# A change to a kernel

A Trainium2 kernel in raw Bass. Each change is traced through the code before it is run; then its result is given, and at the end why.

## The inputs

From the reference program:

~~~python
kernel_name = 'mk_flamingo_gated_d1_seqx_r4_7e94e8'
~~~

The reference program's inputs, by name, type and shape:

~~~text
x: float32 [4, 512, 512]
ctx_1024: float32 [4, 512, 256]
g_xattn: float32 [1]
g_ffn: float32 [1]
L0_xattn_Wq: float32 [128, 256]
L0_xattn_bq: float32 [128]
L0_xattn_Wk: float32 [128, 256]
L0_xattn_bk: float32 [128]
L0_ffn_gate_w: float32 [1408, 512]
L0_ffn_up_w: float32 [1408, 512]
L0_ffn_down_w: float32 [512, 1408]
L0_ffn_gate_s: float32 [1408]
L0_ffn_up_s: float32 [1408]
L0_ffn_down_s: float32 [512]
~~~

## The kernel

This version passes the check below. Parts that the changes do not touch are left out, as marked.

~~~python
import concourse.bass as bass
from concourse import mybir
from concourse.alu_op_type import AluOpType as ALU
from contextlib import ExitStack
P = 128
B, S, C, D, F = 4, 512, 256, 128, 1408
T = S // P
CT = C // P
NU = F // P
UW = 2 * T * P + S
EPS = 1e-5
HI, LO = 0, 1
Q, K = 0, 1
GATE, UP = 0, 1
WARM_UP = 8
DMA = 16
RAW = 2
CTX = 3
AHEAD = 3
EVENTS = [("unit", 1), ("unit", 2), ("unit", 3), ("unit", 4), ("unit", 5), ("turn", (0, 1)),
          ("unit", 6), ("turn", (2,)), ("unit", 7), ("turn", (3,)), ("unit", 8), ("unit", 9), ("unit", 10),
          ("unit", NU)]
LAST_EVENTS = [e for e in EVENTS if e[0] == "unit" and e[1] < NU]
NE = len(EVENTS)
NTURN = sum(e[0] == "turn" for e in EVENTS)
STATS_AFTER, NORM_AFTER, SHIFT_AFTER = 2, 4, 7
FLAG_BATCH, FLAG_TURN = 1, (2,)
def flamingo_kernel(nc, x, xT, ctxT, wqk, consts, wu, down_s, out):
    f32, f32r, i32 = mybir.dt.float32, mybir.dt.float32r, mybir.dt.int32
    ACT = mybir.ActivationFunctionType
    AX = mybir.AxisListType
    ds = bass.ds
    with ExitStack() as stack:
        def sb(name, shape, dt=f32):
            return stack.enter_context(nc.sbuf_tensor(name, shape, dt))
        def sem(name):
            return stack.enter_context(nc.semaphore(name))
        X = sb("X", [P, B * T, S])
        Whi = sb("Whi", [P, NU, UW], f32r)
        wraw = sb("wraw", [P, RAW, UW])
        actT = sb("actT", [P, 2, 2, T, S], f32r)
        mixT = sb("mixT", [P, 2, T, S], f32r)
        work = sb("work", [P, T, S])
        xraw = sb("xraw", [P, T, S])
        xn = sb("xn", [P, T, S])
        craw = sb("craw", [P, CTX, CT, S])
        dsb = sb("dsb", [P, S])
        ident = sb("ident", [P, P])
        ones = sb("ones", [P, 1])
        half = sb("half", [P, T])
# ... lines 51 to 65 left out
        rinv = sb("rinv", [P, T])
# ... lines 67 to 70 left out
        csp = [late[:, q * 2048:(q + 1) * 2048].rearrange("p (a c s) -> p a c s", a=2, c=CT) for q in range(2)]
# ... lines 72 to 78 left out
        scaled = xraw
        wlo = actT[:, 1, LO, :, :].rearrange("p k s -> p (k s)")
        def fl(ap):
            return ap.bitcast(f32)
        sc = stack.enter_context(nc.psum_tensor("sc", [P, T, S], f32))
        slot = stack.enter_context(nc.psum_tensor("slot", [P, T, S], f32))
        wqk_in, small_in, xt_in, dsb_in = (sem(n) for n in ("wqk_in", "small_in", "xt_in", "dsb_in"))
        ctx_in = [sem(f"ctx_in{b}") for b in range(B)]
        ctx0_half_in, ctx0_half_hi, ctx0_half_lo = (sem(n) for n in ("ctx0_half_in", "ctx0_half_hi", "ctx0_half_lo"))
# ... lines 88 to 91 left out
        wqk_hi, wqk_lo, ctx_hi = sem("wqk_hi"), sem("wqk_lo"), sem("ctx_hi")
        ctx_lo = [sem(f"ctx_lo{b}") for b in range(B)]
        proj_done, qk_hi, qk_lo = sem("proj_done"), sem("qk_hi"), sem("qk_lo")
        score_done, max_ready, exp_done, inv_ready, attn_ready = (sem(n) for n in (
            "score_done", "max_ready", "exp_done", "inv_ready", "attn_ready"))
        turned, turned_hi, turned_lo = sem("turned"), sem("turned_hi"), sem("turned_lo")
        xt_hi, xt_lo = sem("xt_hi"), sem("xt_lo")
        stats_raw, stats_ready, var_ready, rstd_ready, s1_ready, scale_ready = (sem(n) for n in (
            "stats_raw", "stats_ready", "var_ready", "rstd_ready", "s1_ready", "scale_ready"))
        mix_done, shifted, x1_added = sem("mix_done"), sem("shifted"), sem("x1_added")
        w_hi, w_checked, odd_summed, odd_total, flag_ready, dsb_ready = (sem(n) for n in (
            "w_hi", "w_checked", "odd_summed", "odd_total", "flag_ready", "dsb_ready"))
        stats2_raw, stats2_ready, var2_ready, rstd2_ready, shift2_ready, normed = (sem(n) for n in (
            "stats2_raw", "stats2_ready", "var2_ready", "rstd2_ready", "shift2_ready", "normed"))
        turned2, first_hi, first_lo = sem("turned2"), sem("first_hi"), sem("first_lo")
        slot_ready, slot_free, silu_done, hid_hi, hid_lo, next_hi = (sem(n) for n in (
            "slot_ready", "slot_free", "silu_done", "hid_hi", "hid_lo", "next_hi"))
        bank_done, out_free, y_ready, y_last, y_out = (sem(n) for n in (
            "bank_done", "out_free", "y_ready", "y_last", "y_out"))
        g_raw, g_wlo, g_stats, g_agg, g_var, g_rstd, g_norm, g_turned, g_thi, g_tlo = (sem(n) for n in (
            "g_raw", "g_wlo", "g_stats", "g_agg", "g_var", "g_rstd", "g_norm", "g_turned", "g_thi", "g_tlo"))
        g_gu, g_silu, g_hid, g_hhi, g_hlo, g_down, g_scaled, g_added, g_out = (sem(n) for n in (
            "g_gu", "g_silu", "g_hid", "g_hhi", "g_hlo", "g_down", "g_scaled", "g_added", "g_out"))
        block = stack.enter_context(nc.Block())
        def by_weights(eng, general, fast):
            eng.wait_ge(flag_ready, 1)
            some = eng.value_load(flag[0:1, 0:1], min_val=0, max_val=1)
            with eng.If(some > 0):
                general()
            with eng.Else():
                fast()
        def events(b):
            for j, (kind, what) in enumerate(LAST_EVENTS if b == B - 1 else EVENTS):
                yield kind, what, b * NE + 1 + j, (1 + j) % 2
        def proj_out(b, m):
            return sc[:, m, :] if b == B - 1 else slot[:, (2, 0, 2)[b] + m, :]
        def gate_up_weight(i, m, k):
            return Whi[:, i, (m * T + k) * P:(m * T + k + 1) * P]
        def down_weight(i):
            return Whi[:, i, 2 * T * P:UW]
        @block.sync
        def _(sp):
            def load_weights(u):
                if u >= RAW:
                    sp.wait_ge(w_checked, u - RAW + 1)
                sp.dma_start(wraw[:, u % RAW, :], wu[u]).then_inc(w_in[u % RAW], DMA)
            def load_xt(b):
                if b > 0:
                    sp.wait_ge(xt_lo, b * T)
                sp.dma_start(xraw[:, :, :].rearrange("p k l -> p (k l)"), xT[b]).then_inc(xt_in, DMA)
            def load_x(b):
                sp.dma_start(X[:, b * T:(b + 1) * T, :].rearrange("p t n -> p (t n)"), x[b]).then_inc(x_in[b], DMA)
            def load_context(b):
                if b == CTX:
                    sp.wait_ge(ctx_lo[0], 1)
                sp.dma_start(craw[:, b % CTX, :, :].rearrange("p c s -> p (c s)"), ctxT[b]).then_inc(ctx_in[b], DMA)
            sp.dma_start(wqraw, wqk).then_inc(wqk_in, DMA)
            sp.dma_start(small[:, :], consts).then_inc(small_in, DMA)
            load_context(1)
            load_context(2)
            load_xt(0)
            load_x(0)
            load_context(3)
            load_x(1)
            sp.dma_start(dsb[:, :], down_s.partition_broadcast(P)).then_inc(dsb_in, DMA)
            load_xt(1)
            load_weights(0)
            load_weights(1)
            load_x(2)
            load_x(3)
            load_xt(2)
            load_xt(3)
            for u in range(2, NU):
                load_weights(u)
            for b in range(B - 1):
                sp.wait_ge(y_ready, (b + 1) * T)
                sp.dma_start(out[b], scaled[:, :, :].rearrange("p t n -> p (t n)")).then_inc(y_out, DMA)
            def last_out():
                b = B - 1
                for t, done, count in ((0, y_ready, b * T + 1), (1, y_last, 1), (2, y_ready, b * T + 2), (3, y_last, 2)):
                    sp.wait_ge(done, count)
                    sp.dma_start(out[b][:, t * S:(t + 1) * S], scaled[:, t, :]).then_inc(y_out, DMA)
            def general():
                last_out()
                sp.wait_ge(y_out, (B - 1 + T) * DMA)
                with sp.Fori(0, B) as b:
                    for i in range(NU):
                        if i == 0:
                            sp.wait_ge(g_norm, b + 1)
                        else:
                            sp.wait_ge(g_wlo, b * NU + i)
                        sp.dma_start(wraw[:, 0, :], wu[i]).then_inc(g_raw, DMA)
                    sp.wait_ge(g_added, b + 1)
                    sp.dma_start(out[ds(b, 1)].rearrange("o p f -> (o p) f"),
                                 scaled[:, :, :].rearrange("p t n -> p (t n)")).then_inc(g_out, DMA)
                sp.wait_ge(g_out, B * DMA)
            def fast():
                last_out()
                sp.wait_ge(y_out, (B - 1 + T) * DMA)
            by_weights(sp, general, fast)
        @block.tensor
        def _(pe):
            MM = nc.tensor.matmul
            def project(b):
                w, ctx = wqs, csp[b % 2]
                if b == 0:
                    pe.wait_ge(ctx0_half_hi, 1)
                else:
                    pe.wait_ge(ctx_hi, b + 1)
                if b == 2:
                    pe.wait_ge(qk_lo, 2)
                if b == B - 1:
                    pe.wait_ge(exp_done, T + 2)
                for m in (Q, K):
                    steps = [(HI, HI, 0), (LO, HI, 0), (HI, HI, 1), (LO, HI, 1), (HI, LO, 0), (HI, LO, 1)]
                    for n, (wp, cp, c) in enumerate(steps):
                        if b == 0 and m == Q and (wp, n) == (LO, 1):
                            pe.wait_ge(wqk_lo, 1)
                        if b == 0 and m == Q and n == 2:
                            pe.wait_ge(ctx_hi, 1)
                        if b == 0 and m == Q and n == 4:
                            pe.wait_ge(ctx0_half_lo, 1)
                        if m == Q and n == (5 if b == 0 else 4):
                            pe.wait_ge(ctx_lo[b], 1)
                        last = MM(proj_out(b, m), w[:, wp, m, c, :], ctx[:, cp, c, :],
                                  start=(n == 0), stop=(n == len(steps) - 1))
                    last.then_inc(proj_done, 1)
            def scores(b):
                qk = qks[b % 2]
# ... lines 221 to 224 left out
                for t in range(T):
# ... lines 226 to 229 left out
                    MM(sc[:, t, :], qk[:, LO, Q, q], qk[:, HI, K, :], start=False, stop=False)
                    MM(sc[:, t, :], qk[:, HI, Q, q], qk[:, LO, K, :], start=False, stop=True).then_inc(score_done, 1)
            def turn(bank, src, k):
                for t in range(T):
                    last = nc.tensor.transpose(bank[:, t * P:(t + 1) * P], src[:, t, k * P:(k + 1) * P], ident[:, :])
                return last
            def turn_attention(b, h):
                pe.wait_ge(attn_ready, (b + 1) * T)
                if b == 0:
                    pe.wait_ge(qk_lo, 4 + 2 * h)
                else:
                    pe.wait_ge(x1_added, (b - 1) * T + 2 * h + 2)
                turn(slot[:, 2 * h, :], work, 2 * h)
                turn(slot[:, 2 * h + 1, :], work, 2 * h + 1).then_inc(turned, 1)
            def mix(b, t):
                if t == 0:
                    pe.wait_ge(turned_lo, 2 * b + 1)
                pe.wait_ge(xt_lo, b * T + t + 1)
                steps = [s for h in range(2) for s in
                         [(k, xp, HI) for k in (2 * h, 2 * h + 1) for xp in (HI, LO)] +
                         [(k, HI, LO) for k in (2 * h, 2 * h + 1)]]
                for n, (k, xp, ap) in enumerate(steps):
                    if t == 0 and n == 6:
                        pe.wait_ge(turned_hi, 2 * b + 2)
                    if t == 0 and n == 10:
                        pe.wait_ge(turned_lo, 2 * b + 2)
                    last = MM(slot[:, t, :], actT[:, 0, xp, k, t * P:(t + 1) * P], mixT[:, ap, k, :],
                              start=(n == 0), stop=(n == len(steps) - 1))
                last.then_inc(mix_done, 1)
            def gate_up(b, i, s):
                pe.wait_ge(w_hi, i % NU + 1)
                buf = (b + 1 + i // NU) % 2
                for m in (GATE, UP):
                    for k in range(T):
                        for ap in (HI, LO):
                            last = MM(sc[:, 2 * s + m, :], gate_up_weight(i % NU, m, k), actT[:, buf, ap, k, :],
                                      start=(k == 0 and ap == HI), stop=(k == T - 1 and ap == LO))
                last.then_inc(slot_ready, 1)
            def down_step(i, t, hp):
                return MM(slot[:, t, :], mixT[:, hp, i % T, t * P:(t + 1) * P], down_weight(i),
                          start=(i == 0 and hp == HI), stop=(i == NU - 1 and hp == LO))
            def down(b, i):
                pe.wait_ge(hid_lo, b * NU + i + 1)
                for t in range(T):
                    if i == 0 and b == 0:
                        pe.wait_ge(x1_added, (B - 1) * T + t + 1)
                    if i == 0 and b > 0:
                        pe.wait_ge(out_free, (b - 1) * T + t + 1)
                    for hp in (HI, LO):
                        last = down_step(i, t, hp)
                    if i == NU - 1:
                        last.then_inc(bank_done, 1)
            def downs_after(b, i):
                if b < B - 1 or i < NU - 3:
                    return [i - 1]
                return {NU - 3: [], NU - 2: [], NU - 1: [NU - 4, NU - 3]}[i]
            def last_downs(b):
                pe.wait_ge(hid_lo, (b + 1) * NU)
                for t in range(T):
                    for i in (NU - 2, NU - 1):
                        for hp in (HI, LO):
                            last = down_step(i, t, hp)
                    last.then_inc(bank_done, 1)
            pe.wait_ge(ident_ready, 2)
            for n in range(WARM_UP):
                MM(sc[:, 0, 0:P], ident[:, :], ident[:, :], start=True, stop=True)
            pe.wait_ge(wqk_hi, 1)
            project(0)
# ... lines 298 to 300 left out
            for b in range(B):
                turn_attention(b, 0)
                if b < B - 1:
                    scores(b + 1)
                else:
                    pe.wait_ge(first_hi, 2)
                    pe.wait_ge(first_lo, 2)
                    gate_up(0, 0, 0)
                turn_attention(b, 1)
                mix(b, 0)
                mix(b, 1)
                if b == 0:
                    project(3)
                mix(b, 2)
                if b == 2:
                    pe.wait_ge(exp_done, B * T)
                    pe.wait_ge(normed, T)
                    for k in range(T):
                        last = turn(sc[:, k, :], xn, k)
                        if k % 2:
                            last.then_inc(turned2, 1)
                mix(b, 3)
            for b in range(B):
                for kind, what, e, s in events(b):
                    if e >= 2:
                        pe.wait_ge(slot_free, e - 1)
                    if kind == "unit":
                        if what == NU:
# ... lines 329 to 332 left out
                    else:
                        for n, k in enumerate(what):
                            if k == 0:
                                pe.wait_ge(normed, (b + 2) * T)
                            last = turn(sc[:, 2 * s + n, :], xn, k)
                        last.then_inc(slot_ready, 1)
                        if b == FLAG_BATCH and what == FLAG_TURN:
                            pe.wait_ge(odd_summed, 1)
                            MM(sc[0:1, 2 * s + 1, 0:1], oddp[:, 0:1], ones[:, 0:1], start=True, stop=True).then_inc(odd_total, 1)
            last_downs(B - 1)
            def general():
                with pe.Fori(0, B) as b:
                    pe.wait_ge(g_norm, b + 1)
                    for k in range(T):
                        last = turn(sc[:, k, :], xn, k)
                    last.then_inc(g_turned, 1)
                    pe.wait_ge(g_tlo, b + 1)
                    for i in range(NU):
                        pe.wait_ge(g_wlo, b * NU + i + 1)
                        for m in (GATE, UP):
                            for k in range(T):
                                low = wlo_part(m, k)
                                MM(sc[:, m, :], gate_up_weight(i, m, k), actT[:, 0, HI, k, :], start=(k == 0), stop=False)
                                MM(sc[:, m, :], gate_up_weight(i, m, k), actT[:, 0, LO, k, :], start=False, stop=False)
                                last = MM(sc[:, m, :], low, actT[:, 0, HI, k, :], start=False, stop=(k == T - 1))
                        last.then_inc(g_gu, 1)
                        pe.wait_ge(g_hlo, b * NU + i + 1)
                        for t in range(T):
                            h = slice(t * P, (t + 1) * P)
                            MM(slot[:, t, :], mixT[:, HI, 0, h], down_weight(i), start=(i == 0), stop=False)
                            MM(slot[:, t, :], mixT[:, LO, 0, h], down_weight(i), start=False, stop=False)
                            last = MM(slot[:, t, :], mixT[:, HI, 0, h], wlo[:, 2 * T * P:UW], start=False, stop=(i == NU - 1))
                        last.then_inc(g_down, 1)
            def wlo_part(m, k):
                return wlo[:, (m * T + k) * P:(m * T + k + 1) * P]
            def fast():
                pe.nop()
            by_weights(pe, general, fast)
        @block.scalar
        def _(act):
            A = nc.scalar.activation
            def context_hi(b):
                act.wait_ge(ctx_in[b], DMA)
                if b > 1:
                    act.wait_ge(proj_done, 2 * (b - 1))
                A(csp[b % 2][:, HI, :, :], craw[:, b % CTX, :, :], ACT.Copy).then_inc(ctx_hi, 1)
            def project_hi(b, m):
                act.wait_ge(proj_done, 2 * b + m + 1)
                if b > 1:
                    act.wait_ge(score_done, (b - 1) * T)
                A(qks[b % 2][:, HI, m, :], proj_out(b, m), ACT.Identity, bias=bias[:, m:m + 1]).then_inc(qk_hi, 1)
            def exp(b, t):
                act.wait_ge(max_ready, b * T + t + 1)
                A(work[:, t, :], sc[:, t, :], ACT.Exp, bias=nmax[:, t:t + 1],
                  accum_out=rsum[:, t:t + 1]).then_inc(exp_done, 1)
            def divide(b, t):
                act.wait_ge(inv_ready, b * T + t + 1)
                A(work[:, t, :], work[:, t, :], ACT.Copy, scale=rinv[:, t:t + 1]).then_inc(attn_ready, 1)
            def turned_hi_half(b, h):
                k = 2 * h
                act.wait_ge(turned, 2 * b + h + 1)
                A(mixT[:, HI, k:k + 2, :], slot[:, k:k + 2, :], ACT.Copy).then_inc(turned_hi, 1)
            def x_hi(b, t):
                if t == 0:
                    act.wait_ge(xt_in, (b + 1) * DMA)
                if b > 0:
                    act.wait_ge(mix_done, (b - 1) * T + t + 1)
                cols = slice(t * P, (t + 1) * P)
                A(actT[:, 0, HI, :, cols], xraw[:, :, cols], ACT.Copy).then_inc(xt_hi, 1)
            def weights_hi(u):
                act.wait_ge(w_in[u % RAW], (u // RAW + 1) * DMA)
                A(Whi[:, u, :], wraw[:, u % RAW, :], ACT.Copy).then_inc(w_hi, 1)
            def norm(b):
                act.wait_ge(shift2_ready, b + 1)
                if b == 1:
                    act.wait_ge(turned2, 2)
                for t in range(T):
                    A(xn[:, t, :], X[:, b * T + t, :], ACT.Identity, bias=nb2[:, t:t + 1], scale=rs2[:, t:t + 1]).then_inc(normed, 1)
            def shift(b, t):
                act.wait_ge(scale_ready, b + 1)
                act.wait_ge(normed, b * T + t + 1)
                row = X[:, b * T + t, :]
                A(row, row, ACT.Identity, bias=nb[:, b * T + t:b * T + t + 1]).then_inc(shifted, 1)
            for c in range(CT):
                act.dma_start(craw[:, 0, c, :], ctxT[0][:, c * S:(c + 1) * S]).then_inc((ctx0_half_in, ctx_in[0])[c], DMA)
            act.wait_ge(wqk_in, DMA)
            A(wqs[:, HI, :, :, :].rearrange("p m c d -> p (m c d)"), wqraw, ACT.Copy).then_inc(wqk_hi, 1)
            for c in range(CT):
                act.wait_ge((ctx0_half_in, ctx_in[0])[c], DMA)
                A(csp[0][:, HI, c, :], craw[:, 0, c, :], ACT.Copy).then_inc((ctx0_half_hi, ctx_hi)[c], 1)
            context_hi(1)
            act.wait_ge(small_in, DMA)
            project_hi(0, Q)
            project_hi(0, K)
            A(tg[:, :], g2, ACT.Tanh).then_inc(tanh_ready, 1)
            context_hi(2)
            project_hi(1, Q)
            project_hi(1, K)
            for t in range(T):
                exp(0, t)
            project_hi(2, Q)
            x_hi(0, 0)
            project_hi(2, K)
            x_hi(0, 1)
            for b in range(B - 1):
                turned_hi_half(b, 0)
                if b == 0:
# ... lines 440 to 466 left out
            def silu(e, u, s):
                act.wait_ge(slot_ready, e + 1)
                A(silu_out[:, s, :], sc[:, 2 * s + GATE, :], ACT.Silu, scale=usc[:, GATE, u % NU:u % NU + 1]).then_inc(silu_done, 1)
            def hidden_hi(e, u, n):
                act.wait_ge(slot_free, e + 1)
                A(mixT[:, HI, (u % NU) % T, :], hid[:, n % 2, :], ACT.Copy).then_inc(hid_hi, 1)
# ... lines 473 to 493 left out
            def general():
                with act.Fori(0, B) as b:
                    act.wait_ge(g_turned, b + 1)
                    A(actT[:, 0, HI, :, :], sc[:, :, :], ACT.Copy).then_inc(g_thi, 1)
                    for i in range(NU):
                        act.wait_ge(g_gu, b * NU + i + 1)
                        A(silu_out[:, 0, :], sc[:, GATE, :], ACT.Silu, scale=usc[:, GATE, i:i + 1]).then_inc(g_silu, 1)
                        act.wait_ge(g_hid, b * NU + i + 1)
                        A(mixT[:, HI, 0, :], hid[:, 0, :], ACT.Copy).then_inc(g_hhi, 1)
            def fast():
                act.nop()
            by_weights(act, general, fast)
        @block.vector
        def _(dve):
            V = nc.vector
            def context_lo(b):
                dve.wait_ge(ctx_hi, b + 1)
                V.tensor_tensor(csp[b][:, LO, :, :], craw[:, b, :, :], fl(csp[b][:, HI, :, :]),
                                ALU.subtract).then_inc(ctx_lo[b], 1)
            def project_lo(b, m):
                dve.wait_ge(qk_hi, 2 * b + m + 1)
                V.scalar_tensor_tensor(out=qks[b % 2][:, LO, m, :], in0=proj_out(b, m), scalar=bias[:, m:m + 1],
                                       in1=fl(qks[b % 2][:, HI, m, :]), op0=ALU.add, op1=ALU.subtract).then_inc(qk_lo, 1)
            def row_max(b, t):
                dve.wait_ge(score_done, b * T + t + 1)
                V.tensor_reduce(nmax[:, t:t + 1], sc[:, t, :], AX.X, ALU.max, negate=True).then_inc(max_ready, 1)
            def inverse_sums(b, t, n):
                dve.wait_ge(exp_done, b * T + t + n)
                V.reciprocal(rinv[:, t:t + n], rsum[:, t:t + n]).then_inc(inv_ready, n)
            def row_stats(b, tiles):
                dve.wait_ge(x_in[b], DMA)
                for t in tiles:
                    V.bn_stats(st[:, t, :], X[:, b * T + t, :]).then_inc(stats_raw, 1)
            def mean_scale(b):
                dve.wait_ge(stats_raw, (b + 1) * T)
                for t in range(T):
                    V.bn_aggr(mv[:, t, :], st[:, t, :]).then_inc(stats_ready, 1)
                dve.wait_ge(stats_ready, (b + 1) * T)
                V.tensor_scalar(ve[:, :], mv[:, :, 1], EPS, None, ALU.add).then_inc(var_ready, 1)
            def mix_scale(b):
                dve.wait_ge(tanh_ready, 1)
                dve.wait_ge(rstd_ready, b + 1)
                r = slice(b * T, (b + 1) * T)
                V.tensor_scalar(s1[:, r], rs[:, :], tg[:, 0:1], None, ALU.mult).then_inc(s1_ready, 1)
                dve.wait_ge(s1_ready, b + 1)
                V.scalar_tensor_tensor(out=nb[:, r], in0=mv[:, :, 0], scalar=-1.0, in1=s1[:, r],
                                       op0=ALU.mult, op1=ALU.mult).then_inc(scale_ready, 1)
            def turned_lo_half(b, h):
                k = 2 * h
                dve.wait_ge(turned_hi, 2 * b + h + 1)
                V.tensor_tensor(mixT[:, LO, k:k + 2, :], slot[:, k:k + 2, :], fl(mixT[:, HI, k:k + 2, :]),
                                ALU.subtract).then_inc(turned_lo, 1)
            def x1(b, t):
                dve.wait_ge(mix_done, b * T + t + 1)
                row = X[:, b * T + t, :]
                V.scalar_tensor_tensor(out=row, in0=slot[:, t, :], scalar=s1[:, b * T + t:b * T + t + 1],
                                       in1=row, op0=ALU.mult, op1=ALU.add).then_inc(x1_added, 1)
            def row_stats2(b):
                dve.wait_ge(x1_added, (b + 1) * T)
                for t in range(T):
                    V.bn_stats(st2[:, t, :], X[:, b * T + t, :]).then_inc(stats2_raw, 1)
            def variance2(b):
                dve.wait_ge(stats2_raw, (b + 1) * T)
                for t in range(T):
                    V.bn_aggr(mv2[:, t, :], st2[:, t, :]).then_inc(stats2_ready, 1)
                dve.wait_ge(stats2_ready, (b + 1) * T)
                V.tensor_scalar(ve2[:, :], mv2[:, :, 1], EPS, None, ALU.add).then_inc(var2_ready, 1)
            def shift2(b):
                dve.wait_ge(rstd2_ready, b + 1)
                V.scalar_tensor_tensor(out=nb2[:, :], in0=mv2[:, :, 0], scalar=-1.0, in1=rs2[:, :],
                                       op0=ALU.mult, op1=ALU.mult).then_inc(shift2_ready, 1)
            def weights_check(u):
                dve.wait_ge(w_hi, u + 1)
                V.scalar_tensor_tensor(out=wraw[:, u % RAW, :], in0=wraw[:, u % RAW, :], scalar=1.0, in1=fl(Whi[:, u, :]),
                                       op0=ALU.mult, op1=ALU.not_equal, accum_out=odd[:, u:u + 1]).then_inc(w_checked, 1)
            dve.wait_ge(wqk_hi, 1)
            V.tensor_tensor(wqs[:, LO, :, :, :].rearrange("p m c d -> p (m c d)"), wqraw,
                            fl(wqs[:, HI, :, :, :].rearrange("p m c d -> p (m c d)")), ALU.subtract).then_inc(wqk_lo, 1)
            for c in range(CT):
                dve.wait_ge((ctx0_half_hi, ctx_hi)[c], 1)
                V.tensor_tensor(csp[0][:, LO, c, :], craw[:, 0, c, :], fl(csp[0][:, HI, c, :]),
                                ALU.subtract).then_inc((ctx0_half_lo, ctx_lo[0])[c], 1)
            context_lo(1)
            dve.wait_ge(small_in, DMA)
            project_lo(0, Q)
            project_lo(0, K)
            project_lo(1, Q)
            for t in range(T):
                row_max(0, t)
            project_lo(1, K)
            for t in range(T):
                inverse_sums(0, t, 1)
                dve.wait_ge(inv_ready, t + 1)
                V.tensor_scalar(work[:, t, :], work[:, t, :], rinv[:, t:t + 1], None, ALU.mult).then_inc(attn_ready, 1)
            project_lo(2, Q)
            project_lo(2, K)
            row_stats(0, range(T))
            mean_scale(0)
            for b in range(B - 1):
                turned_lo_half(b, 0)
                for t in range(T):
                    row_max(b + 1, t)
                turned_lo_half(b, 1)
                if b == 0:
                    mix_scale(0)
                row_stats(b + 1, (0,))
                x1(b, 0)
                inverse_sums(b + 1, 0, 2)
                row_stats(b + 1, (1,))
                inverse_sums(b + 1, 2, 2)
                row_stats(b + 1, (2, 3))
                x1(b, 1)
                mean_scale(b + 1)
                if b == 0:
                    project_lo(3, Q)
                    project_lo(3, K)
                if b == 1:
                    row_stats2(0)
                x1(b, 2)
# ... lines 613 to 615 left out
                if b == 2:
                    for h in range(2):
                        dve.wait_ge(first_hi, h + 1)
                        V.tensor_tensor(actT[:, 1, LO, 2 * h:2 * h + 2, :], sc[:, 2 * h:2 * h + 2, :],
                                        fl(actT[:, 1, HI, 2 * h:2 * h + 2, :]), ALU.subtract).then_inc(first_lo, 1)
                x1(b, 3)
                if b == 1:
# ... lines 623 to 628 left out
            weights_check(0)
            dve.wait_ge(dsb_in, DMA)
            V.tensor_scalar(dsb[:, :], dsb[:, :], tg[:, 1:2], None, ALU.mult).then_inc(dsb_ready, 1)
            def hidden(e, u, s, n):
                dve.wait_ge(silu_done, n + 1)
                V.scalar_tensor_tensor(out=hid[:, n % 2, :], in0=sc[:, 2 * s + UP, :], scalar=usc[:, UP, u % NU:u % NU + 1],
                                       in1=silu_out[:, s, :], op0=ALU.mult, op1=ALU.mult).then_inc(slot_free, 1)
            def hidden_lo(u, n):
                dve.wait_ge(hid_hi, n + 1)
                V.tensor_tensor(mixT[:, LO, (u % NU) % T, :], hid[:, n % 2, :], fl(mixT[:, HI, (u % NU) % T, :]),
                                ALU.subtract).then_inc(hid_lo, 1)
# ... lines 640 to 648 left out
            for b in range(B):
                last = b == B - 1
                turns = 0
                for kind, what, e, s in events(b):
# ... lines 653 to 669 left out
                    else:
                        turns += 1
                        if b == FLAG_BATCH and what == FLAG_TURN:
                            dve.wait_ge(odd_total, 1)
                            V.tensor_scalar(flag[:, :], sc[0:1, 2 * s + 1, 0:1], 0.0, None, ALU.is_gt).then_inc(flag_ready, 1)
                        dve.wait_ge(next_hi, b * NTURN + turns)
                        k, n = what[0], len(what)
                        V.tensor_tensor(actT[:, b % 2, LO, k:k + n, :], sc[:, 2 * s:2 * s + n, :],
                                        fl(actT[:, b % 2, HI, k:k + n, :]), ALU.subtract).then_inc(slot_free, 1)
                if b == 0:
                    dve.wait_ge(dsb_ready, 1)
                else:
                    dve.wait_ge(y_out, b * DMA)
                for t in range(T):
                    dve.wait_ge(bank_done, b * T + t + 1)
                    V.tensor_tensor(scaled[:, t, :], slot[:, t, :], dsb[:, :], ALU.mult).then_inc(out_free, 1)
                    if last and t % 2:
                        dve.wait_ge(out_free, b * T + t + 1)
                        dve.wait_ge(shifted, b * T + t + 1)
                        V.tensor_tensor(scaled[:, t, :], X[:, b * T + t, :], scaled[:, t, :], ALU.add).then_inc(y_last, 1)
            def general():
                dve.wait_ge(y_out, (B - 1 + T) * DMA)
                with dve.Fori(0, B) as b:
                    for t in range(T):
                        V.bn_stats(st2[:, t, :], Xrow(b, t)).then_inc(g_stats, 1)
                    dve.wait_ge(g_stats, b * T + T)
                    V.memset(ve2[:, :], 0.0)
                    for t in range(T):
                        V.bn_aggr(mv2[:, t, :], st2[:, t, :]).then_inc(g_agg, 1)
                    dve.wait_ge(g_agg, b * T + T)
                    V.tensor_scalar(ve2[:, :], mv2[:, :, 1], EPS, None, ALU.add).then_inc(g_var, 1)
                    dve.wait_ge(g_rstd, b + 1)
                    for t in range(T):
                        last = V.tensor_scalar(xn[:, t, :], Xrow(b, t), mv2[:, t, 0:1], rs2[:, t:t + 1], ALU.subtract, ALU.mult)
                    last.then_inc(g_norm, 1)
                    dve.wait_ge(g_thi, b + 1)
                    V.tensor_tensor(actT[:, 0, LO, :, :], sc[:, :, :], fl(actT[:, 0, HI, :, :]), ALU.subtract).then_inc(g_tlo, 1)
                    for i in range(NU):
                        dve.wait_ge(g_silu, b * NU + i + 1)
                        V.scalar_tensor_tensor(out=hid[:, 0, :], in0=sc[:, UP, :], scalar=usc[:, UP, i:i + 1],
                                               in1=silu_out[:, 0, :], op0=ALU.mult, op1=ALU.mult).then_inc(g_hid, 1)
                        dve.wait_ge(g_hhi, b * NU + i + 1)
                        V.tensor_tensor(mixT[:, LO, 0, :], hid[:, 0, :], fl(mixT[:, HI, 0, :]), ALU.subtract).then_inc(g_hlo, 1)
                    dve.wait_ge(g_down, b * NU + NU)
                    for t in range(T):
                        V.tensor_tensor(scaled[:, t, :], slot[:, t, :], dsb[:, :], ALU.mult).then_inc(g_scaled, 1)
                    dve.wait_ge(g_scaled, b * T + T)
                    for t in range(T):
                        last = V.tensor_tensor(scaled[:, t, :], Xrow(b, t), scaled[:, t, :], ALU.add)
                    last.then_inc(g_added, 1)
                    dve.wait_ge(g_out, b * DMA + DMA)
            def Xrow(b, t):
                return X[:, :, :].rearrange("p t n -> p (t n)")[:, ds(b * (T * S) + t * S, S)]
            def fast():
                dve.nop()
            by_weights(dve, general, fast)
        @block.gpsimd
        def _(pool):
            G = nc.gpsimd
            G.memset(half[:, :], -0.5).then_inc(const_set, 1)
            G.memset(ones[:, :], 1.0).then_inc(ident_ready, 1)
            G.memset(ident[:, :], 1.0).then_inc(ident_set, 1)
            pool.wait_ge(ident_set, 1)
            G.affine_select(out=ident[:, :], in_=ident[:, :], compare_op=ALU.is_equal, fill=0.0, base=0,
                            pattern=[[-1, P]], channel_multiplier=1).then_inc(ident_ready, 1)
            pool.wait_ge(const_set, 1)
            def x_lo(b, t):
                pool.wait_ge(xt_hi, b * T + t + 1)
                cols = slice(t * P, (t + 1) * P)
                G.tensor_tensor(actT[:, 0, LO, :, cols], xraw[:, :, cols], fl(actT[:, 0, HI, :, cols]),
                                ALU.subtract).then_inc(xt_lo, 1)
            def context_lo(b):
                pool.wait_ge(ctx_hi, b + 1)
                G.tensor_tensor(csp[b % 2][:, LO, :, :], craw[:, b % CTX, :, :], fl(csp[b % 2][:, HI, :, :]),
                                ALU.subtract).then_inc(ctx_lo[b], 1)
            def rstd(b):
                pool.wait_ge(var_ready, b + 1)
                G.tensor_tensor(rs[:, :], ve[:, :], half[:, :], ALU.pow).then_inc(rstd_ready, 1)
            def rstd2(b):
                pool.wait_ge(var2_ready, b + 1)
                G.tensor_tensor(rs2[:, :], ve2[:, :], half[:, :], ALU.pow).then_inc(rstd2_ready, 1)
            context_lo(2)
            x_lo(0, 0)
            x_lo(0, 1)
            rstd(0)
            x_lo(0, 2)
            x_lo(0, 3)
            context_lo(3)
            for b in range(B - 1):
                x_lo(b + 1, 0)
                rstd(b + 1)
                x_lo(b + 1, 1)
                x_lo(b + 1, 2)
                if b == 1:
                    rstd2(0)
                x_lo(b + 1, 3)
            rstd2(1)
            for b in range(B):
                if 0 < b < B - 1:
                    rstd2(b + 1)
                for t in range(T) if b < B - 1 else (0, 2):
                    pool.wait_ge(out_free, b * T + t + 1)
                    pool.wait_ge(shifted, b * T + t + 1)
                    G.tensor_tensor(scaled[:, t, :], X[:, b * T + t, :], scaled[:, t, :], ALU.add).then_inc(y_ready, 1)
            def general():
                with pool.Fori(0, B) as b:
                    pool.wait_ge(g_var, b + 1)
                    G.tensor_tensor(rs2[:, :], ve2[:, :], half[:, :], ALU.pow).then_inc(g_rstd, 1)
                    for i in range(NU):
                        pool.wait_ge(g_raw, b * (NU * DMA) + (i + 1) * DMA)
                        if i == 0:
                            pool.wait_ge(g_tlo, b + 1)
                        else:
                            pool.wait_ge(g_down, b * NU + i)
                        G.tensor_tensor(wlo[:, 0:UW], wraw[:, 0, :], fl(Whi[:, i, :]), ALU.subtract).then_inc(g_wlo, 1)
            def fast():
                pool.nop()
            by_weights(pool, general, fast)
def kernel(**inputs):
# ... lines 789 to 791 left out
    a = {k: np.asarray(v) for k, v in inputs.items()}
    def rows(w, tiles):
        return w.reshape(w.shape[0], tiles, P, -1).transpose(0, 2, 1, 3).reshape(w.shape[0], P, -1)
    def by_unit(w):
        return w.T.reshape(T, P, NU, P).transpose(2, 1, 0, 3).reshape(NU, P, T * P)
# ... lines 797 to 811 left out
    args = [nc.dram_tensor(k, v.shape, mybir.dt.from_np(v.dtype), kind="ExternalInput").ap() for k, v in arrays.items()]
    out = nc.dram_tensor("out", (B, P, T * S), mybir.dt.float32, kind="ExternalOutput").ap()
# ... lines 814 to 817 left out
~~~

## The check

Each version is built for the chip and then run in the instruction-level simulator with its race detector on. The run must end, and the outputs must be finite and agree with the reference within bounds. A version can fail by a data race, a semaphore race, a deadlock, NaN or inf, wrong values, a read of memory that it has not written, or a refusal by the build. The simulator fills memory that was never written with NaN and refuses most reads of bytes that still belong to an earlier tile. The race detector takes semaphore waits and drains, with what follows from them, as order. Queue order serves between TensorE's matmuls and transposes, except in the row-tile case below; on another engine it does not order a compute instruction's write after an earlier compute instruction's read, whatever the distance. It also counts as data races, when nothing orders them, two engines on one PSUM bank and 32-partition quadrant, reads included; two matmuls from different row tiles of one tiling mode into one bank and quadrant; and two Pool instructions in which different Q7 cores both read or both write the same 16 partitions, the cores being counted from each operand's start partition. A wait on an engine's compute instruction covers its earlier compute instructions. Most reads of SBUF or PSUM bytes last written under another tensor's name are refused, padding included.

## Change 1, to the kernel above

~~~diff
--- before.py
+++ after.py
@@ -23,6 +23,8 @@
 LAST_EVENTS = [e for e in EVENTS if e[0] == "unit" and e[1] < NU]
 NE = len(EVENTS)
 NTURN = sum(e[0] == "turn" for e in EVENTS)
+HALVES = (slice(0, S // 2), slice(S // 2, S))
+NOUT = B - 1 + T + 1
 STATS_AFTER, NORM_AFTER, SHIFT_AFTER = 2, 4, 7
 FLAG_BATCH, FLAG_TURN = 1, (2,)
 def flamingo_kernel(nc, x, xT, ctxT, wqk, consts, wu, down_s, out):
@@ -106,8 +108,8 @@
         turned2, first_hi, first_lo = sem("turned2"), sem("first_hi"), sem("first_lo")
         slot_ready, slot_free, silu_done, hid_hi, hid_lo, next_hi = (sem(n) for n in (
             "slot_ready", "slot_free", "silu_done", "hid_hi", "hid_lo", "next_hi"))
-        bank_done, out_free, y_ready, y_last, y_out = (sem(n) for n in (
-            "bank_done", "out_free", "y_ready", "y_last", "y_out"))
+        bank_done, part_done, part_scaled, part_ready, half_scaled, out_free, y_ready, y_last, y_out = (sem(n) for n in (
+            "bank_done", "part_done", "part_scaled", "part_ready", "half_scaled", "out_free", "y_ready", "y_last", "y_out"))
         g_raw, g_wlo, g_stats, g_agg, g_var, g_rstd, g_norm, g_turned, g_thi, g_tlo = (sem(n) for n in (
             "g_raw", "g_wlo", "g_stats", "g_agg", "g_var", "g_rstd", "g_norm", "g_turned", "g_thi", "g_tlo"))
         g_gu, g_silu, g_hid, g_hhi, g_hlo, g_down, g_scaled, g_added, g_out = (sem(n) for n in (
@@ -168,12 +170,18 @@
                 sp.dma_start(out[b], scaled[:, :, :].rearrange("p t n -> p (t n)")).then_inc(y_out, DMA)
             def last_out():
                 b = B - 1
-                for t, done, count in ((0, y_ready, b * T + 1), (1, y_last, 1), (2, y_ready, b * T + 2), (3, y_last, 2)):
-                    sp.wait_ge(done, count)
+                for t in (0, 1):
+                    sp.wait_ge(y_ready, b * T + t + 1)
                     sp.dma_start(out[b][:, t * S:(t + 1) * S], scaled[:, t, :]).then_inc(y_out, DMA)
+                sp.wait_ge(y_last, 1)
+                sp.dma_start(out[b][:, 2 * S:3 * S], scaled[:, 2, :]).then_inc(y_out, DMA)
+                for n, half in enumerate(HALVES):
+                    sp.wait_ge(y_last, n + 2)
+                    sp.dma_start(out[b][:, (T - 1) * S + half.start:(T - 1) * S + half.stop],
+                                 scaled[:, T - 1, half]).then_inc(y_out, DMA)
             def general():
                 last_out()
-                sp.wait_ge(y_out, (B - 1 + T) * DMA)
+                sp.wait_ge(y_out, NOUT * DMA)
                 with sp.Fori(0, B) as b:
                     for i in range(NU):
                         if i == 0:
@@ -187,7 +195,7 @@
                 sp.wait_ge(g_out, B * DMA)
             def fast():
                 last_out()
-                sp.wait_ge(y_out, (B - 1 + T) * DMA)
+                sp.wait_ge(y_out, NOUT * DMA)
             by_weights(sp, general, fast)
         @block.tensor
         def _(pe):
@@ -241,21 +249,21 @@
                     pe.wait_ge(x1_added, (b - 1) * T + 2 * h + 2)
                 turn(slot[:, 2 * h, :], work, 2 * h)
                 turn(slot[:, 2 * h + 1, :], work, 2 * h + 1).then_inc(turned, 1)
-            def mix(b, t):
-                if t == 0:
-                    pe.wait_ge(turned_lo, 2 * b + 1)
-                pe.wait_ge(xt_lo, b * T + t + 1)
-                steps = [s for h in range(2) for s in
-                         [(k, xp, HI) for k in (2 * h, 2 * h + 1) for xp in (HI, LO)] +
-                         [(k, HI, LO) for k in (2 * h, 2 * h + 1)]]
-                for n, (k, xp, ap) in enumerate(steps):
-                    if t == 0 and n == 6:
-                        pe.wait_ge(turned_hi, 2 * b + 2)
-                    if t == 0 and n == 10:
-                        pe.wait_ge(turned_lo, 2 * b + 2)
-                    last = MM(slot[:, t, :], actT[:, 0, xp, k, t * P:(t + 1) * P], mixT[:, ap, k, :],
-                              start=(n == 0), stop=(n == len(steps) - 1))
-                last.then_inc(mix_done, 1)
+            def mix(b, tiles):
+                for h in range(2):
+                    steps = [(k, xp, HI) for k in (2 * h, 2 * h + 1) for xp in (HI, LO)] + [(k, HI, LO) for k in (2 * h, 2 * h + 1)]
+                    for t in tiles:
+                        if t == 0:
+                            pe.wait_ge((turned_lo, turned_hi)[h], 2 * b + 1 + h)
+                        if h == 0:
+                            pe.wait_ge(xt_lo, b * T + t + 1)
+                        for n, (k, xp, ap) in enumerate(steps):
+                            if t == 0 and h == 1 and n == 4:
+                                pe.wait_ge(turned_lo, 2 * b + 2)
+                            last = MM(slot[:, t, :], actT[:, 0, xp, k, t * P:(t + 1) * P], mixT[:, ap, k, :],
+                                      start=(h == 0 and n == 0), stop=(h == 1 and n == len(steps) - 1))
+                        if h == 1:
+                            last.then_inc(mix_done, 1)
             def gate_up(b, i, s):
                 pe.wait_ge(w_hi, i % NU + 1)
                 buf = (b + 1 + i // NU) % 2
@@ -265,9 +273,9 @@
                             last = MM(sc[:, 2 * s + m, :], gate_up_weight(i % NU, m, k), actT[:, buf, ap, k, :],
                                       start=(k == 0 and ap == HI), stop=(k == T - 1 and ap == LO))
                 last.then_inc(slot_ready, 1)
-            def down_step(i, t, hp):
+            def down_step(i, t, hp, stop):
                 return MM(slot[:, t, :], mixT[:, hp, i % T, t * P:(t + 1) * P], down_weight(i),
-                          start=(i == 0 and hp == HI), stop=(i == NU - 1 and hp == LO))
+                          start=(i == 0 and hp == HI), stop=(i == stop and hp == LO))
             def down(b, i):
                 pe.wait_ge(hid_lo, b * NU + i + 1)
                 for t in range(T):
@@ -275,20 +283,32 @@
                         pe.wait_ge(x1_added, (B - 1) * T + t + 1)
                     if i == 0 and b > 0:
                         pe.wait_ge(out_free, (b - 1) * T + t + 1)
+                    final = NU - 4 if (b, t) == (B - 1, T - 1) else NU - 1
                     for hp in (HI, LO):
-                        last = down_step(i, t, hp)
-                    if i == NU - 1:
-                        last.then_inc(bank_done, 1)
+                        last = down_step(i, t, hp, final)
+                    if i == final:
+                        last.then_inc(bank_done if i == NU - 1 else part_done, 1)
             def downs_after(b, i):
                 if b < B - 1 or i < NU - 3:
                     return [i - 1]
-                return {NU - 3: [], NU - 2: [], NU - 1: [NU - 4, NU - 3]}[i]
+                return {NU - 3: [], NU - 2: [], NU - 1: [NU - 4]}[i]
             def last_downs(b):
-                pe.wait_ge(hid_lo, (b + 1) * NU)
-                for t in range(T):
-                    for i in (NU - 2, NU - 1):
+                a, y, z = NU - 3, NU - 2, NU - 1
+                order = [(0, a), (0, y), (1, a), (0, z), (1, y), (1, z), (2, a), (2, y), (2, z)]
+                waited = 0
+                for t, i in order:
+                    if i > waited:
+                        pe.wait_ge(hid_lo, b * NU + i + 1)
+                        waited = i
+                    for hp in (HI, LO):
+                        last = down_step(i, t, hp, z)
+                    if i == z:
+                        last.then_inc(bank_done, 1)
+                for n, half in enumerate(HALVES):
+                    for i in (a, y, z):
                         for hp in (HI, LO):
-                            last = down_step(i, t, hp)
+                            last = MM(sc[:, 2 + n, half], mixT[:, hp, i % T, (T - 1) * P:T * P], down_weight(i)[:, half],
+                                      start=(i == a and hp == HI), stop=(i == z and hp == LO))
                     last.then_inc(bank_done, 1)
             pe.wait_ge(ident_ready, 2)
             for n in range(WARM_UP):
@@ -307,11 +327,10 @@
                     pe.wait_ge(first_lo, 2)
                     gate_up(0, 0, 0)
                 turn_attention(b, 1)
-                mix(b, 0)
-                mix(b, 1)
+                mix(b, (0, 1))
                 if b == 0:
                     project(3)
-                mix(b, 2)
+                mix(b, (2,))
                 if b == 2:
                     pe.wait_ge(exp_done, B * T)
                     pe.wait_ge(normed, T)
@@ -319,7 +338,7 @@
                         last = turn(sc[:, k, :], xn, k)
                         if k % 2:
                             last.then_inc(turned2, 1)
-                mix(b, 3)
+                mix(b, (3,))
             for b in range(B):
                 for kind, what, e, s in events(b):
                     if e >= 2:
@@ -417,9 +436,8 @@
                 act.dma_start(craw[:, 0, c, :], ctxT[0][:, c * S:(c + 1) * S]).then_inc((ctx0_half_in, ctx_in[0])[c], DMA)
             act.wait_ge(wqk_in, DMA)
             A(wqs[:, HI, :, :, :].rearrange("p m c d -> p (m c d)"), wqraw, ACT.Copy).then_inc(wqk_hi, 1)
-            for c in range(CT):
-                act.wait_ge((ctx0_half_in, ctx_in[0])[c], DMA)
-                A(csp[0][:, HI, c, :], craw[:, 0, c, :], ACT.Copy).then_inc((ctx0_half_hi, ctx_hi)[c], 1)
+            act.wait_ge(ctx_in[0], DMA)
+            A(csp[0][:, HI, 1, :], craw[:, 0, 1, :], ACT.Copy).then_inc(ctx_hi, 1)
             context_hi(1)
             act.wait_ge(small_in, DMA)
             project_hi(0, Q)
@@ -430,6 +448,7 @@
             project_hi(1, K)
             for t in range(T):
                 exp(0, t)
+            divide(0, 3)
             project_hi(2, Q)
             x_hi(0, 0)
             project_hi(2, K)
@@ -520,6 +539,9 @@
             def inverse_sums(b, t, n):
                 dve.wait_ge(exp_done, b * T + t + n)
                 V.reciprocal(rinv[:, t:t + n], rsum[:, t:t + n]).then_inc(inv_ready, n)
+            def divide(b, t):
+                dve.wait_ge(inv_ready, b * T + t + 1)
+                V.tensor_scalar(work[:, t, :], work[:, t, :], rinv[:, t:t + 1], None, ALU.mult).then_inc(attn_ready, 1)
             def row_stats(b, tiles):
                 dve.wait_ge(x_in[b], DMA)
                 for t in tiles:
@@ -566,6 +588,8 @@
                 dve.wait_ge(w_hi, u + 1)
                 V.scalar_tensor_tensor(out=wraw[:, u % RAW, :], in0=wraw[:, u % RAW, :], scalar=1.0, in1=fl(Whi[:, u, :]),
                                        op0=ALU.mult, op1=ALU.not_equal, accum_out=odd[:, u:u + 1]).then_inc(w_checked, 1)
+            dve.wait_ge(ctx0_half_in, DMA)
+            V.tensor_copy(csp[0][:, HI, 0, :], craw[:, 0, 0, :]).then_inc(ctx0_half_hi, 1)
             dve.wait_ge(wqk_hi, 1)
             V.tensor_tensor(wqs[:, LO, :, :, :].rearrange("p m c d -> p (m c d)"), wqraw,
                             fl(wqs[:, HI, :, :, :].rearrange("p m c d -> p (m c d)")), ALU.subtract).then_inc(wqk_lo, 1)
@@ -581,28 +605,30 @@
             for t in range(T):
                 row_max(0, t)
             project_lo(1, K)
-            for t in range(T):
-                inverse_sums(0, t, 1)
-                dve.wait_ge(inv_ready, t + 1)
-                V.tensor_scalar(work[:, t, :], work[:, t, :], rinv[:, t:t + 1], None, ALU.mult).then_inc(attn_ready, 1)
+            inverse_sums(0, 0, 2)
+            divide(0, 0)
+            divide(0, 1)
+            inverse_sums(0, 2, 2)
+            divide(0, 2)
             project_lo(2, Q)
             project_lo(2, K)
-            row_stats(0, range(T))
-            mean_scale(0)
             for b in range(B - 1):
                 turned_lo_half(b, 0)
                 for t in range(T):
                     row_max(b + 1, t)
                 turned_lo_half(b, 1)
                 if b == 0:
+                    row_stats(0, range(T))
+                    mean_scale(0)
+                inverse_sums(b + 1, 0, 2)
+                row_stats(b + 1, (0,))
+                inverse_sums(b + 1, 2, 2)
+                if b == 0:
                     mix_scale(0)
-                row_stats(b + 1, (0,))
                 x1(b, 0)
-                inverse_sums(b + 1, 0, 2)
-                row_stats(b + 1, (1,))
-                inverse_sums(b + 1, 2, 2)
-                row_stats(b + 1, (2, 3))
+                row_stats(b + 1, (1, 2))
                 x1(b, 1)
+                row_stats(b + 1, (3,))
                 mean_scale(b + 1)
                 if b == 0:
                     project_lo(3, Q)
@@ -680,15 +706,27 @@
                     dve.wait_ge(dsb_ready, 1)
                 else:
                     dve.wait_ge(y_out, b * DMA)
-                for t in range(T):
-                    dve.wait_ge(bank_done, b * T + t + 1)
-                    V.tensor_tensor(scaled[:, t, :], slot[:, t, :], dsb[:, :], ALU.mult).then_inc(out_free, 1)
-                    if last and t % 2:
-                        dve.wait_ge(out_free, b * T + t + 1)
-                        dve.wait_ge(shifted, b * T + t + 1)
-                        V.tensor_tensor(scaled[:, t, :], X[:, b * T + t, :], scaled[:, t, :], ALU.add).then_inc(y_last, 1)
+                if not last:
+                    for t in range(T):
+                        dve.wait_ge(bank_done, b * T + t + 1)
+                        V.tensor_tensor(scaled[:, t, :], slot[:, t, :], dsb[:, :], ALU.mult).then_inc(out_free, 1)
+                else:
+                    dve.wait_ge(part_done, 1)
+                    V.tensor_tensor(scaled[:, 3, :], slot[:, 3, :], dsb[:, :], ALU.mult).then_inc(part_scaled, 1)
+                    for t in range(T - 1):
+                        dve.wait_ge(bank_done, b * T + t + 1)
+                        V.tensor_tensor(scaled[:, t, :], slot[:, t, :], dsb[:, :], ALU.mult).then_inc(out_free, 1)
+                    dve.wait_ge(out_free, b * T + 3)
+                    dve.wait_ge(shifted, b * T + 3)
+                    V.tensor_tensor(scaled[:, 2, :], X[:, b * T + 2, :], scaled[:, 2, :], ALU.add).then_inc(y_last, 1)
+                    dve.wait_ge(part_ready, 1)
+                    for n, half in enumerate(HALVES):
+                        dve.wait_ge(bank_done, b * T + 4 + n)
+                        V.tensor_tensor(work[:, 0, half], sc[:, 2 + n, half], dsb[:, half], ALU.mult).then_inc(half_scaled, 1)
+                        dve.wait_ge(half_scaled, n + 1)
+                        V.tensor_tensor(scaled[:, 3, half], work[:, 0, half], scaled[:, 3, half], ALU.add).then_inc(y_last, 1)
             def general():
-                dve.wait_ge(y_out, (B - 1 + T) * DMA)
+                dve.wait_ge(y_out, NOUT * DMA)
                 with dve.Fori(0, B) as b:
                     for t in range(T):
                         V.bn_stats(st2[:, t, :], Xrow(b, t)).then_inc(g_stats, 1)
@@ -751,10 +789,10 @@
             context_lo(2)
             x_lo(0, 0)
             x_lo(0, 1)
-            rstd(0)
+            context_lo(3)
             x_lo(0, 2)
             x_lo(0, 3)
-            context_lo(3)
+            rstd(0)
             for b in range(B - 1):
                 x_lo(b + 1, 0)
                 rstd(b + 1)
@@ -767,7 +805,11 @@
             for b in range(B):
                 if 0 < b < B - 1:
                     rstd2(b + 1)
-                for t in range(T) if b < B - 1 else (0, 2):
+                if b == B - 1:
+                    pool.wait_ge(part_scaled, 1)
+                    pool.wait_ge(shifted, B * T)
+                    G.tensor_tensor(scaled[:, 3, :], X[:, B * T - 1, :], scaled[:, 3, :], ALU.add).then_inc(part_ready, 1)
+                for t in range(T) if b < B - 1 else (0, 1):
                     pool.wait_ge(out_free, b * T + t + 1)
                     pool.wait_ge(shifted, b * T + t + 1)
                     G.tensor_tensor(scaled[:, t, :], X[:, b * T + t, :], scaled[:, t, :], ALU.add).then_inc(y_ready, 1)
~~~

### Trace

1. Hunks in order.
 - Constants: `HALVES` = columns 0:256 and 256:512; `NOUT` = 3+4+1 = 8.
 - Semaphores: `part_done`, `part_scaled`, `part_ready`, `half_scaled`.
 - SP: `last_out` and both final waits on `y_out`.
 - PE `mix`: takes a tile list, half outermost; slot banks, `turned_lo`, `turned_hi`, `xt_lo`, `mix_done`.
 - PE `down_step`, `down`, `downs_after`, `last_downs`: slot banks 0..3, sc banks 2 and 3, `hid_lo`, `bank_done`, `part_done`.
 - PE calls of `mix`.
 - ACT: context half 0 copy removed; `divide(0, 3)` added.
 - DVE: `divide`; `tensor_copy` into csp[0] HI half 0; batch 0 division; loop order of statistics, inverse sums and `mix_scale`; last output through `work[:, 0, half]`.
 - `NOUT` in the DVE general path.
 - Pool: order of `context_lo(3)`, `rstd(0)`; last batch addition of row 3, then t = 0, 1.

2. Does csp[0] HI half 0 still have a writer before every read? DVE waits `ctx0_half_in` 16, copies, and increments `ctx0_half_hi`. PE's first matmul waits `ctx0_half_hi` 1, and DVE's own subtraction waits it too. ACT's `context_hi(2)` overwrites csp[0] after `proj_done` 2; PE reached that only after `ctx0_half_hi`, `ctx0_half_lo` and `ctx_lo[0]`. The reload of `craw` buffer 0 waits `ctx_lo[0]`, a later DVE increment that covers the copy. The output is f32r and the input fp32 in SBUF, both legal for DVE. The Trainium skill does not say how a DVE copy rounds to f32r; if HI kept more bits, the error would be in the low part only. That remains a small doubt.

3. Can `ctx_hi` 1 be met early? ACT's first `ctx_hi` increment is the half 1 copy; `context_hi(1)` makes it 2. The thresholds 1, 2, 3, 4 keep their meaning.

4. Batch 0 division. ACT: exp(0,0..3), then `divide(0, 3)` waits `inv_ready` 4. DVE: `inverse_sums(0,0,2)` waits `exp_done` 2 and gives 2; divides 0 and 1; `inverse_sums(0,2,2)` waits `exp_done` 4 and gives 4; divide 2. There is no cycle, since ACT has issued all four exps. `work[:, 3, :]` is written by ACT's exp, and the same-engine reread follows through `exp_done` and `inv_ready`. `attn_ready` gets 3 from DVE and 1 from ACT; PE waits the full 4, and batch 1 increments need `scores(1)`, which follows that wait.

5. Is `rinv` overwritten while read? `inverse_sums(1,0,2)` waits `exp_done` 6. exp(1,1) waited `max_ready` 6, which DVE raised after its divides, so its own reads are ordered. ACT's read of `rinv[3]` precedes exp(1,3), and `inverse_sums(1,2,2)` waits `exp_done` 8. Closed.

6. DVE statistics. `row_stats(0)` and `mean_scale(0)` now follow `turned_lo_half(0, 1)`. `mean_scale(0)` waits `stats_raw` 4 and `stats_ready` 4, so `row_stats(1, (0,))` may overwrite `st[:, 0]`, and x1(0,·) may overwrite X rows. Does `mean_scale(1)` overwrite `mv` under `mix_scale(0)`? It waits `stats_raw` 8, whose increment by tile 3 comes after `mix_scale(0)` on DVE, and that covers it. `ve` is free because `mix_scale(0)` waited `rstd_ready` 1. Pool's `rstd(1)` waits `var_ready` 2, raised after DVE read `rs`.

7. Can Pool's order deadlock? `context_lo(3)` waits `ctx_hi` 4. Its ACT copy needs `ctx_in[3]` and `proj_done` 4; its place in ACT's list is left out, but the old kernel needed it before project(3), which PE issues before mix tile 2. mix tiles 0 and 1 need `xt_lo` 2, and both x_lo calls precede `context_lo(3)`. `rstd(0)` now follows x_lo(0,3); DVE waits for it in `mix_scale(0)`. x_hi(0,3) needs `xt_in`, and divide(0,3), before it on ACT, needs inverse sums, which DVE issues before `mix_scale(0)`. PE waits on `x1_added` only in batch 1. No cycle appears in the printed lines.

8. Inverse sums before x1(b,0): exp(b+1,3) needs scores(b+1) and `max_ready`, both before. Should ACT first run x_hi(b+1,0), it waits `mix_done`, which PE raises without x1. If it also needs `xt_in` for batch 1, that load waits `xt_lo` 4, which Pool raises before `rstd(0)`. Closed.

9. `mix(b, (0, 1))`. h = 0, t = 0: waits `turned_lo` 2b+1 and `xt_lo` 4b+1, six matmuls into bank 0, the first with start. t = 1: `xt_lo` 4b+2, bank 1, which held the first half's transposes and has been read by ACT and DVE under the same `turned_lo`. h = 1, t = 0: `turned_hi` 2b+2 before the HI operands, `turned_lo` 2b+2 at n = 4, before LO operands. t = 1 follows in PE order. The open groups lie in different banks, so neither clears the other's bits (PSUM page of the Trainium skill). Each tile has 12 matmuls as before. `mix(b, (2,))` and `(3,)` write banks 2 and 3 after `turned_lo` 2b+2. Does the earlier need for `xt_lo` 4b+2 block? x_lo(b,1) stands behind rstd(b), whose `mean_scale(b)` is in DVE's iteration b-1 after x1(b-1,1); nothing there needs mix(b).

10. Last downs. Batch 3 units run `down` for 0..7: unit 7 gives [6], 8 and 9 give [], 10 gives [7]. For t = 3 `final` is 7, so `part_done` becomes 1 at i = 7; for t < 3 `final` is 10 and does not arise in `down`. `last_downs` waits `hid_lo` 42 for unit 8, 43 for unit 9, 44 for unit 10; tiles 0..2 get 8, 9 and 10 once each. Operands sit in mixT 0, 1, 2 and are not rewritten. `bank_done` goes 12 to 15, then 16 and 17 from the halves.

11. Are sc banks 2 and 3 free? Unit 10 has e = 52, s = 0, banks 0 and 1. Unit 9 has e = 51, s = 1, banks 2 and 3, and PE's wait for `slot_free` 51 does not cover it. But `hid_lo` 44 at (0, 10) comes from DVE's last `hidden_lo`, after `hidden` of unit 9, which itself waited for ACT's silu. Both readers are done. Half 0 uses bank 2 and half 1 bank 3, each with its own start on unit 8, so DVE reads bank 2 while PE writes bank 3: no shared bank.

12. DVE's last output. It waits `y_out` 48, so `scaled` has been sent; then `part_done`, and `scaled[:, 3, :]` is written. Pool waits `part_scaled` 1 and `shifted` 16, adds X row 15 = 3·4+3, and raises `part_ready`. DVE waits `part_ready` 1 before it adds the halves, after `half_scaled` 1 and 2. Tile 2 waits `out_free` 15, of 15 in total. Pool adds tiles 0 and 1 on `out_free` 13 and 14. No wait needs `out_free` 16.

13. `work[:, 0, half]`: the last PE reads of `work` precede `bank_done` 16. The lines defining `silu_out` and `hid` are left out; even if they lie in `work`, `bank_done` 16 follows `hid_lo` 44, hence the hidden reads on DVE and the ACT reads before it. Scaling takes one PSUM input, which is legal.

14. SP: `y_ready` 13, 14, then `y_last` 1, 2, 3. Increments of `y_out` are 3+2+1+2 = 8 = `NOUT`. The local name `half` is bound in SP, PE and DVE functions only; Pool still reads the tensor. The general path starts on `y_out` 128, and PE's sc writes wait `g_norm` from DVE.

15. No fault was found. The riskiest new access is PE's write of sc banks 2 and 3, closed by `pe.wait_ge(hid_lo, b * NU + i + 1)` with i = 10. What remains open is the unprinted ACT order and the rounding of the DVE copy. The forecast is that the version passes.

Verdict before the run: it passes the check (chance of passing: 87 in 100).

### Result

The version passed the check. It also gave the right result on a Trainium2 chip.

## Why change 1 passed

A near version failed with a data race:

~~~text
PsumBankConflict: PSUM bank conflict (core 0): DVE READ(slot) and the earlier PE WRITE(slot) both use PSUM bank 7, partitions 0-31, and nothing orders them: the earlier instruction is PE instruction #1487 and engine DVE is only synchronized with PE instructions through #1481.
Prior Instruction I-1926 :  PE Matmult out=[dt.float32@slot_set+1792:[[2048, 128], [1, 256]]] in=[dt.float32r@Whi_set+16640:[[16896, 128], [1, 256]], dt.float32r@mixT_set+3456:[[4096, 128], [1, 128]]] start_tensor_calc=False stop_tensor_calc=True tile_size=(128, 128) tile_position=(0, 0)  update:S[bank_done]++1
[cut]
~~~

From that version to this one (the hunks that bear on the fault; 2 others are left out):

~~~diff
--- before.py
+++ after.py
@@ -274,7 +274,7 @@
                                       start=(k == 0 and ap == HI), stop=(k == T - 1 and ap == LO))
                 last.then_inc(slot_ready, 1)
-            def down_step(i, t, hp, cols=slice(0, S)):
-                return MM(slot[:, t, cols], mixT[:, hp, i % T, t * P:(t + 1) * P], down_weight(i)[:, cols],
-                          start=(i == 0 and hp == HI), stop=(i == NU - 1 and hp == LO and cols.stop == S))
+            def down_step(i, t, hp, stop):
+                return MM(slot[:, t, :], mixT[:, hp, i % T, t * P:(t + 1) * P], down_weight(i),
+                          start=(i == 0 and hp == HI), stop=(i == stop and hp == LO))
             def down(b, i):
                 pe.wait_ge(hid_lo, b * NU + i + 1)
@@ -284,8 +284,9 @@
                     if i == 0 and b > 0:
                         pe.wait_ge(out_free, (b - 1) * T + t + 1)
+                    final = NU - 4 if (b, t) == (B - 1, T - 1) else NU - 1
                     for hp in (HI, LO):
-                        last = down_step(i, t, hp)
-                    if i == NU - 1:
-                        last.then_inc(bank_done, 1)
+                        last = down_step(i, t, hp, final)
+                    if i == final:
+                        last.then_inc(bank_done if i == NU - 1 else part_done, 1)
             def downs_after(b, i):
                 if b < B - 1 or i < NU - 3:
@@ -301,11 +302,12 @@
                         waited = i
                     for hp in (HI, LO):
-                        last = down_step(i, t, hp)
+                        last = down_step(i, t, hp, z)
                     if i == z:
                         last.then_inc(bank_done, 1)
-                for half in HALVES:
+                for n, half in enumerate(HALVES):
                     for i in (a, y, z):
                         for hp in (HI, LO):
-                            last = down_step(i, T - 1, hp, half)
+                            last = MM(sc[:, 2 + n, half], mixT[:, hp, i % T, (T - 1) * P:T * P], down_weight(i)[:, half],
+                                      start=(i == a and hp == HI), stop=(i == z and hp == LO))
                     last.then_inc(bank_done, 1)
             pe.wait_ge(ident_ready, 2)
@@ -710,18 +712,18 @@
                         V.tensor_tensor(scaled[:, t, :], slot[:, t, :], dsb[:, :], ALU.mult).then_inc(out_free, 1)
                 else:
-                    def down_scaled(n, t, cols=slice(0, S)):
-                        dve.wait_ge(bank_done, b * T + n + 1)
-                        V.tensor_tensor(scaled[:, t, cols], slot[:, t, cols], dsb[:, cols], ALU.mult).then_inc(out_free, 1)
-                    def x1_joined(n, t, cols=slice(0, S)):
-                        dve.wait_ge(out_free, b * T + n + 1)
-                        dve.wait_ge(shifted, b * T + t + 1)
-                        V.tensor_tensor(scaled[:, t, cols], X[:, b * T + t, cols], scaled[:, t, cols], ALU.add).then_inc(y_last, 1)
-                    down_scaled(0, 0)
-                    down_scaled(1, 1)
-                    down_scaled(2, 2)
-                    x1_joined(2, 2)
+                    dve.wait_ge(part_done, 1)
+                    V.tensor_tensor(scaled[:, 3, :], slot[:, 3, :], dsb[:, :], ALU.mult).then_inc(part_scaled, 1)
+                    for t in range(T - 1):
+                        dve.wait_ge(bank_done, b * T + t + 1)
+                        V.tensor_tensor(scaled[:, t, :], slot[:, t, :], dsb[:, :], ALU.mult).then_inc(out_free, 1)
+                    dve.wait_ge(out_free, b * T + 3)
+                    dve.wait_ge(shifted, b * T + 3)
+                    V.tensor_tensor(scaled[:, 2, :], X[:, b * T + 2, :], scaled[:, 2, :], ALU.add).then_inc(y_last, 1)
+                    dve.wait_ge(part_ready, 1)
                     for n, half in enumerate(HALVES):
-                        down_scaled(3 + n, 3, half)
-                        x1_joined(3 + n, 3, half)
+                        dve.wait_ge(bank_done, b * T + 4 + n)
+                        V.tensor_tensor(work[:, 0, half], sc[:, 2 + n, half], dsb[:, half], ALU.mult).then_inc(half_scaled, 1)
+                        dve.wait_ge(half_scaled, n + 1)
+                        V.tensor_tensor(scaled[:, 3, half], work[:, 0, half], scaled[:, 3, half], ALU.add).then_inc(y_last, 1)
             def general():
                 dve.wait_ge(y_out, NOUT * DMA)
~~~

The danger is at the end of `last_downs`: PE is still writing the second column half of the last tile while DVE reads the first. One PSUM bank and 32-partition quadrant is the unit of conflict, so disjoint columns do not help. The rule is in the check's text, in the Trainium skill's page on PSUM and in the message.

The near version kept both halves in `slot[:, t, cols]`. Its message names the pair: a DVE read of `slot`, and a PE write with `slot_set+1792` and 256 columns. Since 1792 = 3·512 + 256, that is half 1 of tile 3. PE was covered through #1481, and the writer is #1487. The six instructions after #1481 match half 1's three units times two parts, so the reader is likely `down_scaled(3, 3, half)` after `bank_done` 16.

This version writes `MM(sc[:, 2 + n, half], ...)`: half 0 in one `sc` bank, half 1 in the next, and DVE reads `sc[:, 2 + n, half]`. Units 0 to 7 of tile 3 stay in `slot` bank 3, closed by `part_done`; PE does not write that bank again before DVE reads it, and the parts are added in SBUF. Both `sc` banks are free because the PE wait for `hid_lo` 44 comes after DVE's `hidden` for unit 9.

The trace in hindsight. The forecast was right. Step 11 decided it: it frees `sc` banks 2 and 3 through `hid_lo` 44 and notes that DVE reads one bank while PE writes the other, the very conflict the near version met. Step 12 carries the rest, the order through `part_scaled`, `part_ready` and `half_scaled`.

One sentence of step 7 is false: PE does not wait on `x1_added` only in batch 1. `turn_attention` waits for it in every batch after the first, and `down` waits for it at `i == 0 and b == 0`. The slip does not change the verdict: batch 0 of the attention loop still has no such wait. The other steps hold. Recounted: e = 51 and 52, `hid_lo` 42 to 44, `bank_done` 12 to 17, `out_free` 15 and 8 output increments all hold.

The run and the chip result settle step 2's doubt about the rounding of the DVE copy, for these inputs, and step 7's unprinted ACT order. Step 13 rested partly on left-out lines for `silu_out` and `hid`.

To carry over. When the last matmul group of a PSUM tile is split by columns so that another engine can start on the first part, check that each part has its own bank, and that every earlier reader of that bank is behind a wait PE makes before its first write there.
